# A change to a kernel

A Trainium2 kernel in raw Bass. Each change is traced through the code before it is run; then its result is given, and at the end why.

## The inputs

From the reference program:

~~~python
kernel_name = 'mk_decoder_postln_d2_seqx_r4_7a6aaf'
~~~

The reference program's inputs, by name, type and shape:

~~~text
x: float32 [8, 256, 256]
ctx_1024: float32 [8, 256, 256]
itok_BxSx64_0_2047: int32 [8, 256, 64]
mask_SxS_bc0: bool [256, 256]
L0_attn_w_qkv: float32 [768, 256]
L0_attn_w_o: float32 [256, 256]
L0_xattn_Wq: float32 [256, 256]
L0_xattn_Wk: float32 [256, 256]
L0_xattn_Wv: float32 [256, 256]
L0_xattn_hist_W: float32 [256, 512]
L0_xattn_hist_b: float32 [512]
L0_xattn_hist_ln_g: float32 [512]
L0_xattn_hist_ln_b: float32 [512]
L0_xattn_ctx_W1: float32 [512, 128]
L0_xattn_ctx_b1: float32 [128]
L0_xattn_ctx_W2: float32 [128, 1]
L0_xattn_ctx_b2: float32 [1]
L0_xattn_kg_W1: float32 [512, 256]
L0_xattn_kg_b1: float32 [256]
L0_xattn_kg_ln_g: float32 [256]
L0_xattn_kg_ln_b: float32 [256]
L0_xattn_kg_W2: float32 [256, 144]
L0_xattn_kg_b2: float32 [144]
L0_xattn_proj_W: float32 [256, 256]
L0_xattn_proj_b: float32 [256]
L0_ffn_norm1_w: float32 [256]
L0_ffn_norm2_w: float32 [256]
L0_ffn_Wq: float32 [256, 256]
L0_ffn_Wdkv: float32 [128, 256]
L0_ffn_Wuk: float32 [256, 128]
L0_ffn_Wuv: float32 [256, 128]
L0_ffn_Wo: float32 [256, 256]
L0_ffn_ln_g: float32 [128]
L0_ffn_ln_b: float32 [128]
L0_ffn_gate_w: float32 [4, 256]
L0_ffn_gate_b: float32 [4]
L0_ffn_W1: float32 [4, 1024, 256]
L0_ffn_b1: float32 [4, 1024]
L0_ffn_W2: float32 [4, 256, 1024]
L0_ffn_b2: float32 [4, 256]
L1_attn_qkv_w: float32 [768, 256]
L1_attn_qkv_b: float32 [768]
L1_attn_w1w: float32 [64, 256]
L1_attn_w2w: float32 [64, 256]
L1_attn_r1w: float32 [64, 256]
L1_attn_r2w: float32 [64, 256]
L1_attn_memv_w: float32 [256, 256]
L1_attn_memv_b: float32 [256]
L1_attn_memg_w: float32 [16, 256]
L1_attn_memg_b: float32 [16]
L1_attn_mem_scale: float32 [16]
L1_attn_iter_mix: float32 []
L1_attn_out_w: float32 [256, 256]
L1_attn_out_b: float32 [256]
L1_attn_decay_logits: float32 [16]
L1_xattn_W_q: float32 [256, 256]
L1_xattn_W_kv_down: float32 [128, 256]
L1_xattn_W_kv_up: float32 [512, 128]
L1_xattn_W_out: float32 [256, 256]
L1_ffn_W_Q: float32 [256, 256]
L1_ffn_W_K: float32 [256, 256]
L1_ffn_W_O: float32 [256, 256]
L1_ffn_W_inv: float32 [256, 256]
L1_ffn_V_fwd: float32 [8, 256, 64]
L1_ffn_W_fwd: float32 [8, 256, 64]
L1_ffn_U_fwd: float32 [8, 256, 64]
L1_ffn_b_fwd: float32 [8, 256]
L1_ffn_V_inv: float32 [8, 256, 64]
L1_ffn_W_inv_exp: float32 [8, 256, 64]
L1_ffn_U_inv: float32 [8, 256, 64]
L1_ffn_b_inv: float32 [8, 256]
L1_ffn_router_w1: float32 [256, 256]
L1_ffn_router_b1: float32 [256]
L1_ffn_router_w2: float32 [8, 256]
L1_ffn_router_b2: float32 [8]
L1_ffn_alpha_bi: float32 []
L1_ffn_expert_bias: float32 [8]
~~~

## The kernel

This version passes the check below. Parts that the changes do not touch are left out, as marked.

~~~python
from contextlib import ExitStack
from dataclasses import dataclass
import numpy as np
import concourse.bass as bass
from concourse import mybir
F32 = mybir.dt.float32
BF16 = mybir.dt.bfloat16
I32 = mybir.dt.int32
ALU = mybir.AluOpType
ACT = mybir.ActivationFunctionType
AX = mybir.AxisListType
P = 128
B, T, D = 8, 256, 256
# ... lines 14 to 18 left out
NE, HID = 4, 1024
# ... lines 20 to 64 left out
class Steps:
    def __init__(self, eng, own, count=None):
        self.eng, self.own, self.count, self.open = eng, own, {} if count is None else count, {}
    def post(self, ins, sem=None):
        sem = self.own if sem is None else sem
        n = self.count.get(sem.name, 0) + 1
        self.count[sem.name] = n
# ... lines 72 to 78 left out
class Ring:
    def __init__(self, banks, full, free):
        self.banks, self.full, self.free, self.filled, self.taken = banks, full, free, 0, 0
    def claim(self, pe):
        i, n = self.filled % len(self.banks), self.filled // len(self.banks)
        if n:
            pe.wait_ge(self.free[i], n)
        return self.banks[i]
    def fill(self, ins):
        ins.then_inc(self.full[self.filled % len(self.banks)], 1)
        self.filled += 1
    def moved(self, pe):
        for i in range(len(self.banks)):
            n = (self.filled - i + len(self.banks) - 1) // len(self.banks)
            if n:
                pe.wait_ge(self.free[i], n)
    def take(self, eng):
        i = self.taken % len(self.banks)
        eng.wait_ge(self.full[i], self.taken // len(self.banks) + 1)
        return self.banks[i]
    def release(self, steps, ins):
        steps.post(ins, self.free[self.taken % len(self.banks)])
        self.taken += 1
class Bank:
    def __init__(self, bank, full, free):
        self.bank, self.full, self.free = bank, full, free
        self.filled, self.taken, self.last = {to: 0 for to in full}, {to: 0 for to in full}, None
    def moved(self, pe):
        if self.last is not None:
            pe.wait_ge(self.free[self.last], self.filled[self.last])
    def claim(self, pe):
        self.moved(pe)
        return self.bank
    def fill(self, ins, to):
        ins.then_inc(self.full[to], 1)
        self.filled[to] += 1
        self.last = to
    def take(self, eng, to):
        eng.wait_ge(self.full[to], self.taken[to] + 1)
        return self.bank
    def release(self, steps, ins, to):
        steps.post(ins, self.free[to])
        self.taken[to] += 1
# ... lines 122 to 137 left out
def decoder(nc, x, ctxT, itok, hist, lay0, lay1, const, negm, feat, gate_d, kern_d, x4_d, q_d, k_d, out):
    with ExitStack() as ctx:
# ... lines 140 to 162 left out
        arena = sb("arena", [P, LAY1_N + 9700])
# ... lines 164 to 173 left out
        def w1(name):
            a, n = LAY1_AT[name]
            return arena[:, a:a + n]
# ... lines 177 to 179 left out
        def k3(ap, k):
            return ap.rearrange("p (k n) -> p k n", k=k)
# ... lines 182 to 241 left out
        gate_s = sb("gate_s", [P, 64])
# ... lines 243 to 281 left out
        def columns(pe, bank, w, actT, m0=0):
            for m in range(2):
                for k in range(KT):
                    ins = pe.matmul(bank[:, m * T:(m + 1) * T], w[:, k, m0 + m * P:m0 + (m + 1) * P], actT[:, k, :],
                                    start=k == 0, stop=k == KT - 1)
            return ins
        def flat(ap):
            return ap.rearrange("p t d -> p (t d)")
        def two(bank, n=256):
            return bank[:, 0:2 * n].rearrange("p (a b) -> p a b", a=2)
# ... lines 292 to 300 left out
        def move(dve, st, ring, dst):
            bank = ring.take(dve)
            ring.release(st, dve.tensor_copy(dst, two(bank)))
# ... lines 304 to 317 left out
        def layernorm(dve, st, w, dst, src, n, flag=None):
# ... lines 319 to 361 left out
        def move_v_act(act, sa, ring, dst):
            bank = ring.take(act)
            for t in range(TT):
                ins = act.activation(vs_diag(dst, t), head_cols(bank[:, t * D:(t + 1) * D]), ACT.Copy)
# ... lines 366 to 373 left out
        def braid(main, n_main, asides):
            done = [0] * len(asides)
            for i in range(n_main):
                if main is not None:
                    next(main)
                for j, (steps, n) in enumerate(asides):
# ... lines 380 to 387 left out
        def score_banks(mode):
            return {"conv": [SM[0], SM[1]], "near": [SM[0], SM[1], SC], "causal": [SM[0], SM[1], SC],
                    "tally": [SM[0], SM[1]], "count": [SM[0], SM[1]]}[mode]
# ... lines 391 to 398 left out
        def attention_pe(pe, mode, inst, nth, hs, KFd, between=None):
# ... lines 400 to 466 left out
            def flip_probs(s):
                n = base + s
                if mode == "count":
# ... lines 470 to 514 left out
        def scale_pe(pe, ring, inst):
# ... lines 516 to 521 left out
            ring.moved(pe)
# ... lines 523 to 527 left out
        def attention_act(act, mode, inst, hs):
# ... lines 529 to 532 left out
            def move_probs(s):
# ... lines 534 to 539 left out
                else:
                    dst, src = PS[n % 4], two(hs.flips[n % len(hs.flips)])
                act.activation(dst, src, ACT.Copy).then_inc(S("probs_moved"), 1)
            def exponentials(s):
# ... lines 544 to 548 left out
                for t in range(TT):
# ... lines 550 to 552 left out
                    if mode == "count":
# ... lines 554 to 558 left out
            for i in range(attention_slots(mode)):
# ... lines 560 to 571 left out
                if i == attention_slots(mode) - 1:
                    act.wait_ge(S("values_done"), PAIRS * (inst + 1))
                    act.activation(hs.flat_out, two(OA), ACT.Copy).then_inc(oa_free, 1)
                yield
        def mask_queries(act, src, hs, factors):
            for k in range(KT):
                for e in range(2):
                    act.activation(hs.queries[:, e, k, 1:T + 1], src[:, k, 1:T + 1], ACT.Copy,
                                   scale=factors[:, e:e + 1]).then_inc(hs.asked, 1)
        def attention_dve(dve, st, mode, inst, nth, hs, counts=None, between=None):
# ... lines 582 to 584 left out
            def mask_scores(s):
# ... lines 586 to 588 left out
                st.post(dve.tensor_tensor(AM[s % 2][:, :, 1:T + 1], two(SC), notmask[:], ALU.mult), S("masked"))
# ... lines 590 to 595 left out
            def row_max(s):
                dve.wait_ge(S("scores_ready"), base + s + 1)
                st.post(dve.tensor_reduce(negmax[:, ORDER[s], :], two(banks[s % NB]), AX.X, ALU.max, negate=True), S("max_ready"))
# ... lines 599 to 606 left out
            for i in range(attention_slots(mode)):
# ... lines 608 to 614 left out
                if mode == "count" and 1 <= i <= PAIRS:
# ... lines 616 to 624 left out
        def scale_dve(dve, st, ring, inst):
# ... lines 626 to 630 left out
            ring.release(st, dve.tensor_tensor(YT[:], two(bank), YT[:], ALU.mult))
            yield
        def idle(n):
            for _ in range(n):
                yield
# ... lines 636 to 663 left out
        rows_of = [nc.dram_tensor(f"rows{g}", ((3 * q.room + q.tiles) * P, D), F32, kind="Internal").ap() for g, q in enumerate(GROUPED)]
# ... lines 665 to 671 left out
        AWR = [Z[0:g1 - g0, i, :] for i, (g0, g1) in enumerate(GROUPS)]
        AWS = [small[0:g1 - g0, 8 + 4 * i:12 + 4 * i] for i, (g0, g1) in enumerate(GROUPS)]
        AWC = [XT[:, 0, 128 * i:128 * i + TT * (g1 - g0) ** 2].rearrange("p (t n) -> p t n", t=TT) for i, (g0, g1) in enumerate(GROUPS)]
        CCR = [(X if i else ZT)[0:g1 - g0].rearrange("p k t -> p (k t)") for i, (g0, g1) in enumerate(GROUPS)]
# ... lines 676 to 689 left out
        with nc.Block() as block:
# ... lines 691 to 715 left out
            def _(pe):
# ... lines 717 to 733 left out
                def hidden(n):
                    ht.moved(pe)
# ... lines 736 to 786 left out
                ht.moved(pe)
                hx.moved(pe)
# ... lines 789 to 804 left out
                ring.moved(pe)
# ... lines 806 to 820 left out
                ring.moved(pe)
# ... lines 822 to 951 left out
            def _(act):
                def evict(n):
                    if n >= 2:
                        act.wait_ge(S("a1_full"), n - 1)
                    for c2 in range(2):
                        bank = ht.take(act)
                        act.activation(EHT[n % 2][:, 2 * c2:2 * c2 + 2, :], two(bank), ACT.Copy).then_inc(ht.free[c2], 1)
# ... lines 959 to 982 left out
                for j, bank in enumerate((SM[0], SM[1], SC)):
                    n = min(3, B - 3 * j) * 144
                    act.activation(KB[:, j * 432:j * 432 + n], bank[:, 0:n], ACT.Copy).then_inc(S("kb_moved"), 1)
# ... lines 986 to 992 left out
        junk = gate_s[:, 40:41]
# ... lines 994 to 1055 left out
        def open_act(act, sa, i, bp):
            yield from idle(3)
            bank = bp.take(act, "act")
            bp.release(sa, act.activation(XT[:, :, 1:T + 1], two(bank), ACT.Copy), "act")
            yield
        def open_pool(pool, i):
            yield from idle(2)
# ... lines 1063 to 1065 left out
        def open_sp(sp, i, x_next):
            yield from idle(2)
# ... lines 1068 to 1072 left out
        def keys_pe(pe, mode, i, bp):
            W = k3(w0("xqkv"), 2)
            for m in range(2):
                bp.fill(columns(pe, bp.claim(pe), W, XT[:, :, 1:T + 1], m * D), "act")
# ... lines 1077 to 1091 left out
        def keys_act(act, sa, mode, i, b, bp):
            bank = bp.take(act, "act")
            bp.release(sa, act.activation(QF[:, :, 1:T + 1], two(bank), ACT.Copy, scale=SCALE), "act")
            yield
            bank = bp.take(act, "act")
            bp.release(sa, act.activation(KF[:, :, 1:T + 1], two(bank), ACT.Copy), "act")
# ... lines 1098 to 1101 left out
            if mode == "near":
                for a in range(3):
                    act.activation(KC[:, 0, a, :], KF[:, 0, 0:T], ACT.Copy,
# ... lines 1105 to 1108 left out
        def keys_dve(dve, st, mode, i, b, bp):
# ... lines 1110 to 1129 left out
            if mode == "near":
                dve.wait_ge(NEAR.asked, 4 * i + 1)
                for j, (i0, i1) in enumerate(((0, 1), (0, 2), (1, 2))):
# ... lines 1133 to 1155 left out
        def keys_pool(pool, ps, mode, i, b):
# ... lines 1157 to 1166 left out
            yield from idle(KEYS)
# ... lines 1168 to 1203 left out
        def scaled_out_pe(pe, inst, hs, bank_of):
            pe.wait_ge(S("rinv_ready"), inst + 1)
            bank = bank_of.claim(pe)
            for t in range(TT):
                ins = pe.transpose(bank[0:H, t * P:(t + 1) * P], hs.rinv[:, t, :], ident)
            bank_of.fill(ins, "dve")
            yield
            bank = bank_of.claim(pe)
            for k in range(KT):
                ins = pe.matmul(bank[:, k * T:(k + 1) * T], k3(c("heads_on"), KT)[0:H, k, :], rT[:], start=True, stop=True)
            bank_of.fill(ins, "dve")
            yield
        def scaled_out_dve(dve, st, inst, hs, bank_of):
            bank = bank_of.take(dve, "dve")
            bank_of.release(st, dve.tensor_copy(rT[:], bank[0:H, 0:T]), "dve")
            yield
            bank = bank_of.take(dve, "dve")
            dve.wait_ge(oa_free, inst + 1)
            bank_of.release(st, dve.tensor_tensor(hs.flat_out, two(bank), hs.flat_out, ALU.mult), "dve")
# ... lines 1223 to 1235 left out
        def join_dve(dve, st, i, inst, bm):
# ... lines 1237 to 1245 left out
            bm.release(st, dve.tensor_copy(XTm, two(bank)), "dve")
            yield
        def join_pool(pool, i):
            yield from idle(2)
# ... lines 1250 to 1254 left out
        def turn_pe(pe, i, bm):
            bm.fill(row_block(pe, bm.claim(pe), XTm, k3(w0("mdkv"), 2), 0, LAT), "dve")
            yield
            for w in ("mq", "mqs"):
                bm.fill(columns(pe, bm.claim(pe), k3(w0(w), 2), XTm), "dve")
# ... lines 1260 to 1278 left out
        def turn_act(act, sm, i, bm):
            yield from idle(3)
            bank = bm.take(act, "act")
            bm.release(sm, act.activation(LT, bank[:, 0:T], ACT.Copy), "act")
# ... lines 1283 to 1285 left out
            yield from idle(2)
            if i == 0:
                act.wait_ge(S("values_clear"), 1)
            move_v_act_b(act, sm, bm, VSc)
            yield
        def turn_dve(dve, st, i, bm):
            bank = bm.take(dve, "dve")
            bm.release(st, dve.tensor_copy(lat, two(bank, LAT)), "dve")
# ... lines 1294 to 1303 left out
            def times(w, to):
                bank = bm.take(dve, "dve")
                bm.release(st, dve.tensor_tensor(to, two(bank), w.unsqueeze(1).broadcast_to([P, KT, T]), ALU.mult), "dve")
# ... lines 1307 to 1323 left out
        def turn_pool(pool, i):
            root_pool(pool, norm_m, 2 * i + 2)
            yield from idle(TURN)
# ... lines 1327 to 1344 left out
        def judge_pool(pool, i):
            yield from idle(2)
            root_pool(pool, norm_e, i + 1)
            yield
        def judge_sp(sp, i, b):
            yield from idle(2)
# ... lines 1351 to 1356 left out
        def move_v_act_b(act, sa, bank_of, dst):
            bank = bank_of.take(act, "act")
            for t in range(TT):
                ins = act.activation(vs_diag(dst, t), head_cols(bank[:, t * D:(t + 1) * D]), ACT.Copy)
                bank_of.release(sa, ins, "act") if t == TT - 1 else sa.post(ins)
# ... lines 1362 to 1381 left out
        def gate_act(act, sm, i, bg):
            bank = bg.take(act, "act")
            bg.release(sm, act.activation(ZT[:], two(bank), ACT.Copy), "act")
# ... lines 1385 to 1387 left out
        first = gate_s[:, 0:NE]
        base = gate_s[:, NE:2 * NE]
        lg = gate_s[:, 8:16].rearrange("p (t e) -> p t e", t=TT)
        top = gate_s[:, 16:18]
        place = gate_s[:, 18:20]
        spot = gate_s[:, 24:32].rearrange("p (t e) -> p t e", t=TT)
        def gate_dve(dve, st, q, i, bg):
            yield
            bank = bg.take(dve, "dve")
            bg.release(st, dve.tensor_tensor(lg, two(bank, NE), w0("gate_b").unsqueeze(1).broadcast_to([P, TT, NE]),
# ... lines 1398 to 1417 left out
            st.post(dve.tensor_tensor(spot, two(bank, NE), base.unsqueeze(1).broadcast_to([P, TT, NE]), ALU.add))
# ... lines 1419 to 1435 left out
        def route_dve(dve, st, g, q):
# ... lines 1437 to 1439 left out
            count, full, ends, more = (listing[one, NE * a:NE * a + NE] for a in range(4))
# ... lines 1441 to 1445 left out
            st.post(dve.tensor_tensor(count, base[one], first[one], ALU.subtract))
            st.post(dve.tensor_scalar(steps, iota[one, 0:K], float(P), None, ALU.mult))
            st.settle()
            st.post(dve.tensor_tensor(over, count.unsqueeze(2).broadcast_to([1, NE, K]),
# ... lines 1450 to 1546 left out
        def tile_act(act, sm, q, j, bg):
            i = (q.first_tile + j) % 2
            bank = bg.take(act, "act")
            act.activation(XST[i], bank[:, 0:D].rearrange("p (k n) -> p k n", k=KT), ACT.Copy).then_inc(S(f"turned{i}"), 1)
            bg.release(sm, act.activation(gate_s[:, 34 + i:35 + i], ones[:, 0:1], ACT.Copy), "act")
            yield
            for half in range(2):
                bank = bg.take(act, "act")
                for m in range(4):
                    f = 4 * half + m
                    ins = act.activation(HTv[i][:, f, :], bank[:, m * P:(m + 1) * P], ACT.Relu, bias=BU[i][:, f:f + 1])
                    if m < 3:
                        sm.post(ins)
                    elif half == 0:
                        bg.release(sm, ins, "act")
                    else:
                        ins.then_inc(S(f"hidden{i}"), 1)
                        bg.release(sm, act.activation(gate_s[:, 34 + i:35 + i], ones[:, 0:1], ACT.Copy), "act")
                yield
            yield
        def tile_dve(dve, st, g, q, j, bg):
# ... lines 1568 to 1578 left out
            bg.release(st, dve.memset(gate_s[:, 36 + n % 2:37 + n % 2], 0.0), "dve")
# ... lines 1580 to 1600 left out
        def finish_act(act, sm, i, bg):
# ... lines 1602 to 1604 left out
            bg.release(sm, act.activation(OT[:, :, 1:T + 1], two(bank), ACT.Copy), "act")
# ... lines 1606 to 1609 left out
            act.activation(FS[:], two(bank), ACT.Copy).then_inc(S("fs_ready"), 1)
            bg.release(sm, act.activation(junk, ones[:, 0:1], ACT.Copy), "act")
            yield
            yield
        def finish_dve(dve, st, i, bg):
# ... lines 1615 to 1630 left out
            bg.release(st, dve.memset(gate_s[:, 32:33], 0.0), "dve")
# ... lines 1632 to 1671 left out
        def layer0_programs(block, mode, x_of, out_of, b_of):
# ... lines 1673 to 1678 left out
            def group_of(i):
                return next(g for g, q in enumerate(groups) if i in q.batches)
# ... lines 1681 to 1688 left out
            def schedule(attend, do):
# ... lines 1690 to 1708 left out
                def chains(*plans):
                    braid(None, max(slots(plan) for plan in plans), beside(*plans))
                chains((("open", 0), ("keys", 0)))
                near(0, (("open", 1),))
                chains((("keys", 1),), (("join", 0),))
# ... lines 1714 to 1727 left out
                chains((("turn", 7),), (("judge", 6), ("gate", 6, "p")), (("tiles", 1, 1, 3),))
                fine(7, (("tiles", 1, 3, 7, 2, "g"),), (("tiles", 1, 4, 7, 2, "m"),))
                chains((("judge", 7), ("gate", 7, "p")), (("tiles", 1, 7, 9, 2, "g"),), (("tiles", 1, 8, 9, 2, "m"),))
                chains((("route", 2),))
                chains((("finish", 3, "p"), ("finish", 4, "p"), ("finish", 5, "p")), (("tiles", 2, 0, 7, 2, "g"),),
                       (("tiles", 2, 1, 7, 2, "m"),))
                chains((("finish", 6, "p"), ("finish", 7, "p")))
            @block.sync
            def _(sp):
                sp.dma_start(Xin[:], x_of(0)).then_inc(S("x_in"), 16)
                def attend(kind, i, inst):
                    yield from idle(attention_slots(kind))
                def do(what, n, *span):
# ... lines 1741 to 1751 left out
                    else:
                        yield from idle(SIZE.get(what, n))
# ... lines 1754 to 1758 left out
            def _(pe):
# ... lines 1760 to 1766 left out
                def do(what, n, *span):
# ... lines 1768 to 1784 left out
                    else:
                        yield from idle(SIZE.get(what, n))
                schedule(attend, do)
            @block.vector
            def _(dve):
# ... lines 1790 to 1795 left out
                def do(what, n, *span):
# ... lines 1797 to 1816 left out
                    else:
                        yield from idle(SIZE.get(what, n))
                schedule(attend, do)
            @block.gpsimd
            def _(pool):
                ps = Steps(pool, S("pool"))
                pool.memset(VSc, 0.0).then_inc(S("values_clear"), 1)
                def attend(kind, i, inst):
                    if kind == "causal":
                        yield from idle(attention_slots(kind))
                    else:
                        yield from near_pool(pool, ps, kind, i)
                def do(what, n, *span):
# ... lines 1830 to 1843 left out
                    elif what == "tiles":
                        yield from idle(TILE * len(range(*span[0:3])))
                    else:
                        yield from idle(SIZE.get(what, n))
                schedule(attend, do)
            @block.scalar
            def _(act):
                bp, bm, bg = (Bank(*spots[name]) for name in ("p", "m", "g"))
                posted = {}
                sp_, sm, sg = (Steps(act, S(f"act_{name}"), posted) for name in ("p", "m", "g"))
                banks, steps = {"p": bp, "m": bm, "g": bg}, {"p": sp_, "m": sm, "g": sg}
                def attend(kind, i, inst):
                    yield from attention_act(act, kind, inst, FINE if kind == "causal" else NEAR)
                def do(what, n, *span):
# ... lines 1858 to 1861 left out
                    elif what == "turn":
                        yield from turn_act(act, sm, n, bm)
# ... lines 1864 to 1871 left out
                    elif what == "join":
                        yield from idle(JOIN)
                    else:
                        yield from idle(SIZE.get(what, n))
# ... lines 1876 to 1891 left out
        with nc.Block() as block:
# ... lines 1893 to 1918 left out
            def _(dve):
# ... lines 1920 to 1982 left out
                for g in range(3):
                    st.post(dve.tensor_scalar(outer[:, 2 * g:2 * g + 2, :], two(SMs[g]), dec, None, ALU.mult))
# ... lines 1985 to 2006 left out
                st.post(dve.tensor_tensor(w1("r2b"), w1("r2b"), w1("eb"), ALU.add))
# ... lines 2008 to 2017 left out
            def turn_square(name):
                def pe_part(pe, bank):
                    for k in range(2):
                        for t in range(2):
                            ins = pe.transpose(bank[:, k * 256 + t * P:k * 256 + (t + 1) * P],
                                               k3(w1(name), 2)[:, t, k * P:(k + 1) * P], ident)
                    return ins
                def act_part(act, bank):
                    return act.activation(turned[name][:], two(bank), ACT.Copy)
                return pe_part, act_part
            def turn_back(br, half):
                def pe_part(pe, bank):
                    for m in range(4):
                        ins = pe.transpose(bank[:, m * P:(m + 1) * P], k3(w1(f"fU{br}"), 4)[:, m, half * P:(half + 1) * P], ident)
                    return ins
                def act_part(act, bank):
                    return act.activation(back_halves[br][half], bank[:], ACT.Copy)
                return pe_part, act_part
            def turn_biases():
                def pe_part(pe, bank):
                    for br in range(2):
                        for k in range(2):
                            n = 2 * br + k
                            pe.transpose(bank[:, n * KE:(n + 1) * KE], k3(w1("b8"), 2)[0:KE, br, k * P:(k + 1) * P],
                                         ident[0:KE, 0:KE])
                    for k in range(2):
                        ins = pe.transpose(bank[:, 256 + k * P:256 + (k + 1) * P], w1("memv_b")[:, k * P:(k + 1) * P], ident)
                    return ins
                def act_part(act, bank):
                    act.activation(bT, bank[:, 0:32], ACT.Copy)
                    return act.activation(mT, bank[:, 256:512].rearrange("p (c n) -> p c n", c=2), ACT.Copy)
                return pe_part, act_part
            def product_half(left, right, to, m):
# ... lines 2051 to 2054 left out
                def act_part(act, bank):
                    return act.activation(to[:, m, :], bank[:], ACT.Copy)
                return pe_part, act_part
            def product_square(left, right, to):
# ... lines 2059 to 2064 left out
                def act_part(act, bank):
                    return act.activation(to, two(bank), ACT.Copy)
                return pe_part, act_part
            def product_back(br, half):
                def pe_part(pe, bank):
                    for j in range(2):
                        m = 2 * half + j
                        for c_ in range(2):
                            ins = pe.matmul(bank[:, j * D:(j + 1) * D], back_halves[br][c_][:, m * P:(m + 1) * P],
                                            k3(w1("fO"), 2)[:, c_, :], start=c_ == 0, stop=c_ == 1)
                    return ins
                def act_part(act, bank):
                    to = k3(w1(f"fU{br}"), 4)[:, 2 * half:2 * half + 2, :]
                    if br:
                        return act.activation(to, two(bank), ACT.Copy, scale=w1("alpha"))
                    return act.activation(to, two(bank), ACT.Copy)
                return pe_part, act_part
            def product_biases():
                def pe_part(pe, bank):
                    for br in range(2):
                        for k in range(2):
                            n = 2 * br + k
                            ins = pe.matmul(bank[0:KE, br * D:(br + 1) * D], bT[:, n * KE:(n + 1) * KE], k3(w1("fO"), 2)[:, k, :],
                                            start=k == 0, stop=k == 1)
                    return ins
                def act_part(act, bank):
                    b8 = k3(w1("b8"), 2)
                    act.activation(b8[0:KE, 0, :], bank[0:KE, 0:D], ACT.Copy)
                    return act.activation(b8[0:KE, 1, :], bank[0:KE, D:2 * D], ACT.Copy, scale=w1("alpha")[0:KE, :])
                return pe_part, act_part
            def product_memory_bias():
                def pe_part(pe, bank):
                    for k in range(2):
                        ins = pe.matmul(bank[:, 0:D], mT[:, k, :], k3(w1("outw"), 2)[:, k, :], start=k == 0, stop=k == 1)
                    return ins
                def act_part(act, bank):
                    return act.activation(w1("memv_b"), bank[:, 0:D], ACT.Copy)
                return pe_part, act_part
            def weight(name):
                return k3(w1(name), 2)
# ... lines 2105 to 2126 left out
            def fold_act(act):
                for u, (_, both, (_, act_part)) in enumerate(folds):
# ... lines 2129 to 2166 left out
        PD = [work[:, 5636 + i * 1024:6660 + i * 1024].rearrange("p (k t) -> p k t", k=4) for i in range(2)]
# ... lines 2168 to 2171 left out
        XC = big[:, 0:512].rearrange("p (k t) -> p k t", k=2)
# ... lines 2173 to 2179 left out
        qkb_masked = gate_s[:, 0:4]
# ... lines 2181 to 2183 left out
        GROUPS_HOT = TT * NI // 8
        HOT_FIRST, HOT_REST, FEED_FIRST, FEED_PART = 10, GROUPS_HOT + 3 - 10, 2, 8
# ... lines 2186 to 2189 left out
        def start_pe(pe, i, ba):
            pe.wait_ge(S(f"x_in{i % 2}"), 16 * (i // 2 + 1))
            ba.fill(turn(pe, ba.claim(pe), X1s[i % 2]), "act")
            yield
            W = k3(w1("qkv"), 2)
            for m in range(2):
                ba.fill(columns(pe, ba.claim(pe), W, XN, m * D), "act")
                yield
            def biased_rows(w, n0, bias, to):
                bank = ba.claim(pe)
# ... lines 2200 to 2204 left out
                ba.fill(ins, to)
            biased_rows(W, 2 * D, w1("qkv_b")[0:1, 2 * D:3 * D], "act")
            yield
            biased_rows(k3(w1("memv"), 2), 0, w1("memv_b")[0:1, :], "dve")
            yield
        def start_act(act, sa, i, ba):
            bank = ba.take(act, "act")
            ba.release(sa, act.activation(XN, two(bank), ACT.Copy), "act")
            yield
            bank = ba.take(act, "act")
# ... lines 2215 to 2222 left out
            ba.release(sa, act.activation(gate_s[:, 8:9], gate_s[:, 9:10], ACT.Copy), "act")
            yield
            bank = ba.take(act, "act")
            for k in range(KT):
                ins = act.activation(K_tally[:, k, :], bank[:, k * T:(k + 1) * T], ACT.Identity,
                                     bias=w1("qkb")[:, 2 + k:3 + k])
                ba.release(sa, ins, "act") if k else sa.post(ins)
            yield
            move_v_act_b(act, sa, ba, VS)
            yield
            yield
        def start_dve(dve, st, i, ba):
            yield from idle(4)
            bank = ba.take(dve, "dve")
            Xi = X1s[i % 2]
            for t in range(TT):
                ins = dve.scalar_tensor_tensor(Xi[:, t, :], bank[:, t * D:(t + 1) * D], Gt[:, t, i:i + 1], Xi[:, t, :],
                                               ALU.mult, ALU.add)
                ba.release(st, ins, "dve") if t else st.post(ins)
            st.settle()
            st.post(dve.tensor_tensor(Xi[:], Xi[:], w1("out_b").unsqueeze(1).broadcast_to([P, TT, D]), ALU.add), S("biased"))
            yield
        def middle_pe(pe, i, bj):
            yield from scaled_out_pe(pe, tally_inst(i), TALLY, bj)
            pe.wait_ge(S("biased"), i + 1)
            bj.fill(summed(pe, bj.claim(pe), X1s[i % 2], YT, k3(w1("outw"), 2)), "dve")
            yield
            pe.wait_ge(S("x2_ready"), TT * (i + 1))
            bj.fill(turn(pe, bj.claim(pe), X2r[i % 2]), "dve")
            yield
        def middle_dve(dve, st, i, bj):
            yield from scaled_out_dve(dve, st, tally_inst(i), TALLY, bj)
            bank = bj.take(dve, "dve")
            layernorm(dve, st, norm_a, token_tiles(X2r[i % 2]), tiles(bank), i + 1, S("x2_ready"))
            st.settle()
            bj.release(st, dve.memset(gate_s[:, 10:11], 0.0), "dve")
            yield
            bank = bj.take(dve, "dve")
            bj.release(st, dve.tensor_copy(XTc, two(bank)), "dve")
            yield
        def middle_pool(pool, i):
            yield from idle(2)
# ... lines 2265 to 2267 left out
        def ask_pe(pe, i, bj):
            pe.wait_ge(S("ctx_in"), 16 * (i + 1))
            bank = bj.claim(pe)
            for k in range(KT):
                ins = pe.matmul(bank[:, 0:T], k3(w1("ydown"), 2)[:, k, :], CT[:, k, :], start=k == 0, stop=k == 1)
            bj.fill(ins, "dve")
            yield
            bj.fill(columns(pe, bj.claim(pe), k3(w1("yq"), 2), XTc), "act")
            yield
            bank = bj.claim(pe)
            for m in range(2):
                ins = pe.matmul(bank[:, m * T:(m + 1) * T], w1("yup")[:, m * P:(m + 1) * P], CD, start=True, stop=True)
            bj.fill(ins, "dve")
            yield
            bank = bj.claim(pe)
            for t in range(TT):
                ins = pe.matmul(bank[:, t * D:(t + 1) * D], CD[:, t * P:(t + 1) * P], w1("yup")[:, D:2 * D],
                                start=True, stop=True)
            bj.fill(ins, "act")
            yield
        def ask_dve(dve, st, i, bj):
            bank = bj.take(dve, "dve")
            st.post(dve.tensor_copy(CD, bank[:, 0:T]), S("cd_ready"))
            st.settle()
            bj.release(st, dve.memset(gate_s[:, 11:12], 0.0), "dve")
            yield
            yield
            bank = bj.take(dve, "dve")
            bj.release(st, dve.tensor_copy(K_count, two(bank)), "dve")
# ... lines 2297 to 2299 left out
        def ask_act(act, sa, i, bj):
            yield
            bank = bj.take(act, "act")
            for k in range(KT):
                for e in range(2):
                    ins = act.activation(QM_count[:, e, k, 1:T + 1], bank[:, k * T:(k + 1) * T], ACT.Copy,
# ... lines 2306 to 2308 left out
            bj.release(sa, act.activation(gate_s[:, 12:13], gate_s[:, 13:14], ACT.Copy), "act")
# ... lines 2310 to 2313 left out
            move_v_act_b(act, sa, bj, VS_count)
            yield
        def end_pe(pe, i, ba):
            yield from scaled_out_pe(pe, count_inst(i), COUNT, ba)
            ba.fill(summed(pe, ba.claim(pe), X2r[i % 2], ZT, k3(w1("yout"), 2)), "dve")
            yield
        def end_dve(dve, st, i, ba):
            yield from scaled_out_dve(dve, st, count_inst(i), COUNT, ba)
            bank = ba.take(dve, "dve")
            layernorm(dve, st, norm_e, token_tiles(Zb[i % 2]), tiles(bank), i + 1, S("z_ready"))
            st.settle()
            ba.release(st, dve.memset(gate_s[:, 14:15], 0.0), "dve")
            yield
        def end_pool(pool, i):
            yield from idle(2)
            root_pool(pool, norm_e, i + 1)
            yield
        def hot_dve(dve, st, i):
            dve.wait_ge(S("idx_in"), 16 * (i + 1))
            st.post(dve.tensor_copy(idx, idx_i), S("idx_used"))
            st.settle()
            st.post(dve.tensor_scalar(idxn, idx, 0.0, float(T), ALU.is_lt, ALU.mult))
            st.settle()
            st.post(dve.tensor_tensor(idx, idx, idxn, ALU.add))
            st.settle()
            st.post(dve.tensor_scalar(idx, idx, 0.0, float(T - 1), ALU.max, ALU.min))
            st.settle()
            yield
            for g in range(GROUPS_HOT):
                n = GROUPS_HOT * i + g
                if n >= 2:
                    dve.wait_ge(S("hot_used"), n - 1)
                t, j0 = g // 8, g % 8 * 8
                for j in range(8):
                    ins = dve.tensor_scalar(oneh[g % 2][:, j, :], iotab, idx[:, t, j0 + j:j0 + j + 1], None, ALU.is_equal)
                    st.post(ins, S("hot_ready") if j == 7 else None)
                yield
            yield
            dve.wait_ge(S("hot_used"), GROUPS_HOT * (i + 1))
            st.post(dve.tensor_copy(Cn[i % 2], two(SC)), S("tally_used"))
            st.settle()
            yield
        def hot_pe(pe, i):
            yield from idle(2)
            if i:
                pe.wait_ge(S("tally_used"), i)
            for g in range(GROUPS_HOT):
                t, j0 = g // 8, g % 8 * 8
                pe.wait_ge(S("hot_ready"), GROUPS_HOT * i + g + 1)
                for j in range(8):
                    ins = pe.matmul(SC[:, t * T:(t + 1) * T], identb[:], oneh[g % 2][:, j, :],
                                    start=j0 + j == 0, stop=j0 + j == NI - 1)
# ... lines 2366 to 2381 stand in the diff
            yield from factors(0, 0)
            yield from factors(0, 1)
            bank = bf.claim(pe)
            for br in range(2):
                for t in range(TT):
                    n = br * 2 + t
                    for k in range(KT):
                        ins = pe.matmul(bank[:, n * KE:(n + 1) * KE], HR[br][:, k, t * P:(t + 1) * P],
                                        k3(w1("r2"), 2)[:, k, :], start=k == 0, stop=k == 1)
            bf.fill(ins, "dve")
            yield
            yield from factors(1, 0)
            yield from factors(1, 1)
            pe.wait_ge(S("wts_ready"), i + 1)
            bank = bf.claim(pe)
            for n in range(4):
                ins = pe.transpose(bank[0:KE, n * P:(n + 1) * P], lg8[:, n, :], ident)
# ... lines 2399 to 2410 stand in the diff
                for br in range(2):
                    for m in range(4):
                        pe.matmul(bank[:, t * D:(t + 1) * D], PD[br][:, m, t * P:(t + 1) * P],
                                  k3(w1(f"fU{br}"), 4)[:, m, :], start=br == 0 and m == 0, stop=False)
                for br in range(2):
                    ins = pe.matmul(bank[:, t * D:(t + 1) * D], WT8[:, br, t * P:(t + 1) * P],
                                    k3(w1("b8"), 2)[0:KE, br, :], start=False, stop=br == 1)
# ... lines 2418 to 2424 stand in the diff
                for m in range(2):
                    ins = act.activation(HR[br][:, m, :], bank[:, m * T:(m + 1) * T], ACT.Gelu, bias=w1("r1b")[:, m:m + 1])
# ... lines 2427 to 2436 stand in the diff
                yield
            yield
            act.wait_ge(S("lg_shift"), i + 1)
            act.activation(lg8, lg8, ACT.Exp).then_inc(S("lg_exp"), 1)
            for n in range(2, 4):
                copy_factors(n)
# ... lines 2443 to 2449 stand in the diff
            st.settle()
            for k in range(KT):
                st.post(dve.tensor_tensor_scan(XC[:, k, :], ones[:], XF[:, k, :], 0.0, ALU.mult, ALU.add), S("cum_ready"))
            yield
            yield
            def product(n):
                dve.wait_ge(S("yw_ready"), 4 * i + n + 1)
                bank = bf.take(dve, "dve")
                bf.release(st, dve.tensor_tensor(PD[n // 2][:, n % 2 * 2:n % 2 * 2 + 2, :], two(bank), YW[n], ALU.mult), "dve")
            for n in range(2):
                yield
                product(n)
                yield
            bank = bf.take(dve, "dve")
            bf.release(st, dve.tensor_tensor(lg8, bank[:, 0:4 * KE].rearrange("p (i e) -> p i e", i=4),
                                             w1("r2b").unsqueeze(1).broadcast_to([P, 4, KE]), ALU.add), "dve")
            st.settle()
            st.post(dve.tensor_reduce(mx4[:, 0, :], lg8, AX.X, ALU.max))
            st.settle()
            st.post(dve.tensor_tensor(lg8, lg8, mx4[:, 0, :].unsqueeze(2).broadcast_to([P, 4, KE]), ALU.subtract),
                    S("lg_shift"))
            yield
            yield
            product(2)
            dve.wait_ge(S("lg_exp"), i + 1)
            st.post(dve.tensor_reduce(mx4[:, 1, :], lg8, AX.X, ALU.add))
            st.settle()
            st.post(dve.reciprocal(mx4[:, 2, :], mx4[:, 1, :]))
            st.settle()
            st.post(dve.tensor_tensor(lg8, lg8, mx4[:, 2, :].unsqueeze(2).broadcast_to([P, 4, KE]), ALU.mult),
                    S("wts_ready"))
            yield
            yield
            product(3)
            yield
            bank = bf.take(dve, "dve")
            bf.release(st, dve.tensor_copy(WT8.rearrange("e a t -> e (a t)"), bank[0:KE, :]), "dve")
# ... lines 2487 to 2496 stand in the diff
                ins = dve.scalar_tensor_tensor(Yf[:, t, :], bank[:, t * D:(t + 1) * D], w1("rn")[:, t:t + 1], Zb[i % 2][:, t, :],
                                               ALU.mult, ALU.add)
                bf.release(st, ins, "dve") if t else st.post(ins)
            st.settle()
            yield
            if i:
                dve.wait_ge(S("out_done"), 16 * i)
            layernorm(dve, st, norm_b, token_tiles(OUT), token_tiles(Yf), i + 1, S("out_ready"))
            st.settle()
            yield
        def feed_pool(pool, i):
            yield from idle(FEED_FIRST + 2 * FEED_PART - 1)
            root_pool(pool, norm_b, i + 1)
            yield
        def layer1_schedule(attend, thread):
            begun = {}
            def steps(plan):
                for what, i, n in plan:
                    if (what, i) not in begun:
# ... lines 2516 to 2518 left out
                        yield
            def beside(plans):
                return [(steps(plan), sum(n for _, _, n in plan)) for plan in plans if plan]
            def chains(*plans):
                braid(None, max(sum(n for _, _, n in plan) for plan in plans), beside(plans))
            def tally(i, *plans):
                braid(attend("tally", i, tally_inst(i)), attention_slots("tally"), beside(plans))
            def count(i, *plans):
                braid(attend("count", i, count_inst(i)), attention_slots("count"), beside(plans))
            def ended(i):
                return (("end", i, END), ("feed", i, FEED_FIRST)) if i >= 0 else ()
            def fed(i):
                return (("feed", i, FEED_PART),) if i >= 0 else ()
            def opened(i):
                return (("start", i, OPEN),) if i < B else ()
            chains(opened(0))
            tally(0, (("hot", 0, HOT_FIRST + HOT_REST),))
            chains((("middle", 0, JOIN),), opened(1))
            for i in range(1, B):
# ... lines 2538 to 2545 stand in the diff
            for name, bank in (("a", PT[1]), ("j", PJ[0]), ("f", PJ[1])):
                spots[name] = (bank, {to: S(f"{name}_full_{to}") for to in ("act", "dve")},
                               {to: S(f"{name}_free_{to}") for to in ("act", "dve")})
            @block.sync
            def _(sp):
                sp.dma_start(X1s[0][:], x4_d[1]).then_inc(S("x_in0"), 16)
                sp.dma_start(idx_i, itok[0]).then_inc(S("idx_in"), 16)
                sp.dma_start(X1s[1][:], x4_d[2]).then_inc(S("x_in1"), 16)
                sp.dma_start(CT[:], ctxT[0]).then_inc(S("ctx_in"), 16)
                for i in range(B + 2):
                    if i + 1 < B:
                        sp.wait_ge(S("idx_used"), i + 1)
                        sp.dma_start(idx_i, itok[i + 1]).then_inc(S("idx_in"), 16)
                    if i + 2 < B:
                        sp.wait_ge(S("x2_ready"), TT * (i + 1))
                        sp.dma_start(X1s[i % 2][:], x4_d[i + 3]).then_inc(S(f"x_in{i % 2}"), 16)
                    if i + 1 < B:
                        sp.wait_ge(S("cd_ready"), i + 1)
                        sp.dma_start(CT[:], ctxT[i + 1]).then_inc(S("ctx_in"), 16)
                    if i >= 2:
                        sp.wait_ge(S("out_ready"), TT * (i - 1))
                        sp.dma_start(out[i - 1], OUT[:]).then_inc(S("out_done"), 16)
                sp.wait_ge(S("idx_in"), 16 * B)
                for p in range(2):
                    sp.wait_ge(S(f"x_in{p}"), 16 * B // 2)
                sp.wait_ge(S("ctx_in"), 16 * B)
                sp.wait_ge(S("out_done"), 16 * B)
            @block.tensor
            def _(pe):
                ba, bj, bf = (Bank(*spots[name]) for name in ("a", "j", "f"))
                def attend(kind, i, inst):
                    if kind == "tally":
                        yield from attention_pe(pe, kind, inst, i, TALLY, K_tally)
                    else:
                        bj.moved(pe)
                        pe.wait_ge(S("count_masked"), i + 1)
                        yield from attention_pe(pe, kind, inst, i, COUNT, K_count)
# ... lines 2583 to 2589 stand in the diff
                ba, bj, bf = (Bank(*spots[name]) for name in ("a", "j", "f"))
                posted = {}
                st, sta, stj, stf, sth = (Steps(dve, S(name), posted) for name in ("dve", "dve_a", "dve_j", "dve_f", "dve_h"))
                st.post(dve.tensor_copy(iotab, c("iota")))
                for k in range(KT):
                    st.post(dve.tensor_tensor(qkb_masked[:, 2 * k:2 * k + 2], parq[:],
                                              w1("qkb")[:, k:k + 1].broadcast_to([P, 2]), ALU.mult), S("qkb_ready"))
                st.settle()
                def attend(kind, i, inst):
                    return attention_dve(dve, st, kind, inst, i, TALLY if kind == "tally" else COUNT, Cn[i % 2])
# ... lines 2600 to 2606 stand in the diff
                pool.memset(VS_count, 0.0).then_inc(S("count_values_clear"), 1)
                def attend(kind, i, inst):
                    return idle(attention_slots(kind))
                def thread(what, i):
                    return {"start": lambda: idle(OPEN), "middle": lambda: middle_pool(pool, i), "ask": lambda: idle(TURN),
                            "end": lambda: end_pool(pool, i), "hot": lambda: idle(HOT_FIRST + HOT_REST),
                            "feed": lambda: feed_pool(pool, i)}[what]()
                layer1_schedule(attend, thread)
            @block.scalar
            def _(act):
                ba, bj, bf = (Bank(*spots[name]) for name in ("a", "j", "f"))
                posted = {}
                sa, sj, sf = (Steps(act, S(name), posted) for name in ("act_a", "act_j", "act_f"))
                def attend(kind, i, inst):
                    return attention_act(act, kind, inst, TALLY if kind == "tally" else COUNT)
# ... lines 2622 to 2628 stand in the diff
    import concourse.bacc as bacc
    from concourse import mybir
    from concourse.bass_utils import run_bass_kernel_spmd as run
    a = {k: np.asarray(v) for k, v in inputs.items()}
    def chunks(w):
        k, n = w.shape
        return w.reshape(k // 128, 128, n).transpose(1, 0, 2).reshape(128, -1)
    def row(v, parts=128):
        return np.broadcast_to(np.reshape(v, (1, -1)), (128, v.size))
    def col(v):
        return v.reshape(-1, 128).T
    def first(w):
        z = np.zeros((128, w.shape[1]), w.dtype)
        z[:w.shape[0]] = w
        return z
    def tokens(v):
        return v.reshape(8, 2, 128, -1).transpose(0, 2, 1, 3)
    def feats(v):
        return v.transpose(0, 2, 1).reshape(8, 2, 128, 256).transpose(0, 2, 1, 3)
# ... lines 2648 to 2743 left out
~~~

## The check

Each version is built for the chip and then run in the instruction-level simulator with its race detector on. The run must end, and the outputs must be finite and agree with the reference within bounds. A version can fail by a data race, a semaphore race, a deadlock, NaN or inf, wrong values, a read of memory that it has not written, or a refusal by the build. The simulator fills memory that was never written with NaN and refuses most reads of bytes that still belong to an earlier tile.

## Change 1, to the kernel above

~~~diff
--- before.py
+++ after.py
@@ -2366,16 +2366,17 @@
                 ins.then_inc(S("hot_used"), 1)
                 yield
             yield
-        def feed_pe(pe, i, ba, bf):
+        def feed_pe(pe, i, ba, bf, bw):
             pe.wait_ge(S("z_ready"), TT * (i + 1))
             bf.fill(turn(pe, bf.claim(pe), Zb[i % 2]), "dve")
             yield
+            bf.moved(pe)
             for bank_of, name in ((ba, "r1"), (bf, "fQ")):
                 bank_of.fill(columns(pe, bank_of.claim(pe), k3(w1(name), 2), XF), "act")
             yield
             pe.wait_ge(S("cum_ready"), KT * (i + 1))
             def factors(br, j):
-                bf.fill(columns(pe, bf.claim(pe), k3(w1(f"fW{br}"), 2), XC, 2 * j * P), "act")
+                bw.fill(columns(pe, bw.claim(pe), k3(w1(f"fW{br}"), 2), XC, 2 * j * P), "act")
                 yield
                 bf.fill(columns(pe, bf.claim(pe), k3(w1(f"fV{br}"), 2), XF, 2 * j * P), "dve")
                 yield
@@ -2399,12 +2400,12 @@
             bf.fill(ins, "dve")
             yield
             for br in range(2):
-                for j in range(2):
-                    bank = bf.claim(pe)
+                for j, bank_of in enumerate((bw, bf)):
+                    bank = bank_of.claim(pe)
                     for m in range(2):
                         ins = pe.matmul(bank[:, m * T:(m + 1) * T], k3(w1("sel8"), 4)[0:KE, 2 * j + m, :], WT8[:, br, :],
                                         start=True, stop=True)
-                    bf.fill(ins, "dve")
+                    bank_of.fill(ins, "dve")
                     yield
             bank = bf.claim(pe)
             for t in range(TT):
@@ -2418,7 +2419,7 @@
             bf.fill(ins, "dve")
             yield
             yield
-        def feed_act(act, sm, i, ba, bf):
+        def feed_act(act, sm, i, ba, bf, bw):
             yield
             for br, bank_of in enumerate((ba, bf)):
                 bank = bank_of.take(act, "act")
@@ -2427,10 +2428,10 @@
                     bank_of.release(sm, ins, "act") if m else sm.post(ins)
             yield
             def copy_factors(n):
-                bank = bf.take(act, "act")
+                bank = bw.take(act, "act")
                 sm.post(act.activation(YW[n], two(bank), ACT.Copy), S("yw_ready"))
                 sm.settle()
-                bf.release(sm, act.activation(gate_s[:, 16:17], gate_s[:, 17:18], ACT.Copy), "act")
+                bw.release(sm, act.activation(gate_s[:, 16:17], gate_s[:, 17:18], ACT.Copy), "act")
             for n in range(2):
                 copy_factors(n)
                 yield
@@ -2443,7 +2444,7 @@
                 yield
                 yield
             yield from idle(7)
-        def feed_dve(dve, st, i, bf):
+        def feed_dve(dve, st, i, bf, bw):
             Yf = Yb[i % 2]
             bank = bf.take(dve, "dve")
             bf.release(st, dve.tensor_copy(XF, two(bank)), "dve")
@@ -2487,10 +2488,10 @@
             st.settle()
             yield
             for br in range(2):
-                for j in range(2):
-                    bank = bf.take(dve, "dve")
-                    bf.release(st, dve.tensor_tensor(PD[br][:, 2 * j:2 * j + 2, :], two(bank), PD[br][:, 2 * j:2 * j + 2, :],
-                                                     ALU.mult), "dve")
+                for j, bank_of in enumerate((bw, bf)):
+                    bank = bank_of.take(dve, "dve")
+                    bank_of.release(st, dve.tensor_tensor(PD[br][:, 2 * j:2 * j + 2, :], two(bank),
+                                                          PD[br][:, 2 * j:2 * j + 2, :], ALU.mult), "dve")
                     yield
             bank = bf.take(dve, "dve")
             for t in range(TT):
@@ -2538,8 +2539,8 @@
                 tally(i, (("ask", i - 1, TURN),), fed(i - 3), ended(i - 2), (("hot", i, HOT_FIRST),))
                 count(i - 1, (("middle", i, JOIN),), opened(i + 1), fed(i - 2), (("hot", i, HOT_REST),))
             chains((("ask", B - 1, TURN),), fed(B - 3), ended(B - 2))
-            count(B - 1, fed(B - 2))
-            chains(fed(B - 2), ended(B - 1))
+            count(B - 1, (("feed", B - 2, 2 * FEED_PART),))
+            chains(ended(B - 1))
             chains((("feed", B - 1, 2 * FEED_PART),))
         with nc.Block() as block:
             spots = {}
@@ -2583,7 +2584,7 @@
                 def thread(what, i):
                     return {"start": lambda: start_pe(pe, i, ba), "middle": lambda: middle_pe(pe, i, bj),
                             "ask": lambda: ask_pe(pe, i, bj), "end": lambda: end_pe(pe, i, ba),
-                            "hot": lambda: hot_pe(pe, i), "feed": lambda: feed_pe(pe, i, ba, bf)}[what]()
+                            "hot": lambda: hot_pe(pe, i), "feed": lambda: feed_pe(pe, i, ba, bf, bj if i == B - 1 else bf)}[what]()
                 layer1_schedule(attend, thread)
             @block.vector
             def _(dve):
@@ -2600,7 +2601,7 @@
                 def thread(what, i):
                     return {"start": lambda: start_dve(dve, sta, i, ba), "middle": lambda: middle_dve(dve, stj, i, bj),
                             "ask": lambda: ask_dve(dve, stj, i, bj), "end": lambda: end_dve(dve, sta, i, ba),
-                            "hot": lambda: hot_dve(dve, sth, i), "feed": lambda: feed_dve(dve, stf, i, bf)}[what]()
+                            "hot": lambda: hot_dve(dve, sth, i), "feed": lambda: feed_dve(dve, stf, i, bf, bj if i == B - 1 else bf)}[what]()
                 layer1_schedule(attend, thread)
             @block.gpsimd
             def _(pool):
@@ -2622,7 +2623,7 @@
                 def thread(what, i):
                     return {"start": lambda: start_act(act, sa, i, ba), "middle": lambda: idle(JOIN),
                             "ask": lambda: ask_act(act, sj, i, bj), "end": lambda: idle(END),
-                            "hot": lambda: idle(HOT_FIRST + HOT_REST), "feed": lambda: feed_act(act, sf, i, ba, bf)}[what]()
+                            "hot": lambda: idle(HOT_FIRST + HOT_REST), "feed": lambda: feed_act(act, sf, i, ba, bf, bj if i == B - 1 else bf)}[what]()
                 layer1_schedule(attend, thread)
 def kernel(**inputs):
     import numpy as np
~~~

### Trace

1. The hunks in order.
 - `feed_pe` gains `bw` and a `bf.moved(pe)` after the turn; the four `fW` products go to `bw`.
 - The four `sel8` products alternate `bw`, `bf`.
 - `feed_act` takes factors from `bw`.
 - `feed_dve` gains `bw`, and its `PD` multiplies alternate `bw`, `bf`.
 - The schedule's tail runs feed 6 for 16 steps beside `count(7)`, then end 7 with the start of feed 7, then 16 steps of feed 7.
 - Three `thread` tables pass `bj if i == B - 1 else bf`: bank `PJ[0]` and the `j_full_*`, `j_free_*` semaphores for batch 7 only.

2. Batches 0 to 6. Here `bw` is `bf`, so fills, takes and releases keep their order. Only `bf.moved(pe)` is new: a wait on `f_free_dve` that covers the turn's release, `bf.release(st, dve.tensor_copy(XF, two(bank)), "dve")`. Could it hang? The second trip of the old loop already waited for that value in `bf.claim`, one `columns` call later. The XF copy needs only the turn's fill, so nothing on VectorE waits for the r1 columns first. It also orders the r1 read of `XF` after its write.

3. Counts on `bj`. Per batch PE fills for "dve": two in `scaled_out_pe`, summed, turn, then CD and yup-K in `ask_pe`, giving 6; VectorE takes 4 in `middle_dve` and 2 in `ask_dve`. For "act": `yq` and the V rows, giving 2; ScalarE takes 2. After batch 7 the counts are 48 and 16 on every engine. Each engine has one `bj` object, so feed 7 continues at `j_full_act` 17 to 20 and `j_full_dve` 49, 50.

4. Are the release counts kept when the Steps object changes from `stj` to `stf`, or `sj` to `sf`? `self.count` is the shared `posted` dict on both engines, keyed by semaphore name. So `j_free_act` goes 16 to 17 and `j_free_dve` 48 to 49. Each has increments from one engine only; no wait can be met by a mixture.

5. Is `PJ[0]` busy when feed 7 takes it? Middle 7 and ask 7 precede `count(7)`, and the count attention starts with `bj.moved(pe)`. The first `bw.claim` again waits `j_free_act` >= 16, posted by the last copy of `move_v_act_b`. Earlier `count(i - 1)` runs beside middle on `bj`, so the count attention does not use that bank. Closed.

6. Feed 7 by hand. PE: fW00 on j, fV00 on f; fW01 on j (waits `j_free_act` 17), fV01 on f; r2 on f; then fW10, fV10, fW11, fV11. ScalarE: copies 0 and 1, then `lg_shift`, `Exp`, copies 2 and 3. VectorE: products 0, 1, r2 and `lg_shift`, product 2, `lg_exp`, `wts_ready`, product 3, `WT8`.
 fW11 waits for copy 2, which waits for `lg_shift`, which needs r2, already filled on f. fV11 waits for product 2, which needs `yw_ready` 31 from copy 2. `wts_ready` needs only `Exp`. No cycle.

7. Can copy n now overwrite `YW[n]` before VectorE has read the previous batch's? Feed 6 products released `bf`; PE claimed `bf` for feed 7's turn after those releases and fills fW00 later. ScalarE waits for that fill. Within the batch, r2's `bf.claim` waits for product 1, before fW10 and fW11 are issued, so even a reuse of slots 0 and 1 by 2 and 3 would be ordered. The definition of `YW` is left out.

8. `HR`: r2 reads both halves. `bf` last held fQ for "act", and fV00's `bf.claim` waits `f_free_act`, posted by ScalarE's second `HR[1]` Gelu. fW00 no longer makes that wait, but fV00 does, ahead of r2. `HR[0]` was issued earlier on ScalarE, whose queue is strict FIFO by the Trainium skill (PSUM page).

9. The `sel8` block for batch 7: br 0 on j (dve 49) and f; br 1 on j (dve 50) and f. PE's br 1 claim of j waits `j_free_dve` 49. The final product does `bf.claim`, which waits only for the br 1, j 1 multiply. Does anything order its read of `PD[1][:, 0:2]`, whose multiply posts `j_free_dve` 50, unawaited by PE?
 That multiply is issued on VectorE immediately before the one awaited. The PSUM page gives VectorE a strict FIFO queue and fires an engine-attached increment at completion. The same form stands in `hot_dve`: only `j == 7` raises `hot_ready`, and PE then reads all eight `oneh` slices. Step 8's `HR[0]` is another case, with different semaphores. So the later completion covers the earlier write. No PE write to `PJ[0]` follows that last read.

10. Products and `PD`: the read-modify-write follows product 3 by `st.settle()` around `WT8`; the changed multiplies touch disjoint quarters. Operands: one PSUM input and one SBUF input, output in SBUF, legal on VectorE.

11. Schedule. Feed has PE segments: turn, columns, 4 for br 0, r2, 4 for br 1, WT8, 4 sel8, final, and an empty one: 18 = 2 + 16. Feed 6 starts with 2 beside ask 7 and gets 16 beside count 7. Feed 5 still finishes before it. Feed 7 gets 2 in `ended(B - 1)` and 16 after. No thread is left unfinished.

12. Could feed 6's second half block beside `count(7)`? All engines braid with the same counts, so a wait refers to the same or an earlier unit of the thread. Its `out_done` >= 96 needs stores of batches 0 to 5. SP iterations 2 to 7 issue them; iteration 6 needs at most `idx_used` 7, `cd_ready` 7 and `out_ready` 10, and 7 only `out_ready` 12. Those events precede count 7. Memory shared between second-half feed buffers and COUNT's buffers cannot be excluded, since those definitions are left out; but feed's `PD`, `lg8` and `YW` were already live beside count.

13. End 7 now runs without feed 6 between its steps. Its own waits stand, among them `rinv_ready`, `oa_free` and `ba` claims, and feed 7's turn still waits for `z_ready`. The r1 read of `XF`, formerly helped by interleaved `bf` claims, is covered by the new `bf.moved(pe)`.

14. No fault follows from the printed lines. The riskiest access is PE's read of `PD[1][:, 0:2]` after a `bf` claim only, closed by VectorE's in-order completion, the basis of `hot_ready`. What remains is overlap in omitted layouts with the tail schedule. The forecast is a pass.

Verdict before the run: it passes the check (chance of passing: 82 in 100).

### Result

The version failed with a data race.

~~~text
RaceCondition: Single-core race (core 0)
WRITE(arena) without proper synchronization with prior op READ(arena) which is PE instruction #8648, but this WRITE is only synchronized with PE instructions through #8646.
Prior Instruction I-23293 :  PE Matmult out=[dt.float32@PJ0_set+256:[[512, 128], [1, 256]]] in=[dt.float32@arena_set+23085:[[25101, 8], [1, 256]], dt.float32@arena_set+15015:[[25101, 8], [1, 128]]] start_tensor_calc=True stop_tensor_calc=True tile_size=(32, 128) tile_position=(0, 0)  update:S[j_full_dve]++1
Current Instruction I-26489 : DVE TensorCopy wait:S[f_full_dve]>=91 out=[dt.float32@arena_set+23085:[[25101, 8], [1, 512]]] in=[dt.float32@PJ1_set:[[512, 8], [1, 512]]]  update:S[f_free_dve]++1
~~~

## Trying a fix

The WRITE, I-26489, is VectorE's `WT8` copy: `f` gets 12 "dve" fills a batch, so `f_full_dve` 91 = 7 * 12 + 7 is batch 7's transpose fill. The READ, PE #8648, fills `j_full_dve` from `PJ0` + 256: batch 7's first `sel8` product, br 0, m 1. #8646 is then the last `WT8` transpose. Formerly that product's `bf.claim(pe)` waited for the copy's `f_free_dve`. With `enumerate((bw, bf))`, its claim of `bj` waits only for copy 3's `j_free_act` 20, so PE may read old `WT8`. Step 9 missed this. PE needs the wait on `bf` before both products; `bf.moved(pe)` supplies exactly it and keeps the alternation. The r1 line already has such a wait; `cum_ready` guards fW00's `XC`, and every other `sel8` product follows this wait.

~~~diff
--- before.py
+++ after.py
@@ -2400,4 +2400,5 @@
             bf.fill(ins, "dve")
             yield
+            bf.moved(pe)
             for br in range(2):
                 for j, bank_of in enumerate((bw, bf)):
~~~

PE now waits for the `WT8` copy's release before any `sel8` product. The copy needs only the transposes already issued, so no cycle arises, and no count changes. In batches 0 to 6 the wait repeats the following claim. What may still show is a later fault in batch 7: the final product reads `PD[1][:, 0:2]` behind the awaited last multiply, which VectorE's order covers, or an overlap in an omitted layout. Both look unlikely. Chance of passing: 90 in 100.

The patched version passed the check.

The run confirms that the wait on `bf` removes the reported race and that no later fault shows; a chip was not tried. The patch cures the fault. It gives up none of the bank alternation: in batch 7 the added wait holds the first `sel8` product only for data that it reads, and in batches 0 to 6 the next claim makes the same wait. The pass also includes the read of `PD[1][:, 0:2]` from step 9.

## Why change 1 failed

The rule is in the code: `Bank.moved`, which `claim` calls, waits only for the last release of its own bank. Before the change, the first `bf.claim(pe)` of the loop thus covered the operand copied out of that bank as well. A chip can be harmed: the Trainium skill (the big-picture page) calls unsynced concurrent access to the same memory a real hazard, and PE could multiply by batch 6's weights (not run).

The trace in hindsight. Step 9 is where the fault was missed, though what it says of `PD` holds. It tests only the second claim of `bj` and the late read of `PD[1][:, 0:2]`, and never asks who writes `WT8` before the first `sel8` matmul. The printed `bf.release(st, dve.tensor_copy(WT8.rearrange("e a t -> e (a t)"), bank[0:KE, :]), "dve")` and `pe.wait_ge(self.free[self.last], self.filled[self.last])` in `Bank.moved` together show the hole.

Step 8 asked the right question of `HR`, where a later `bf.claim` still precedes r2. For `WT8` the first `bf.claim` comes only after the first two `sel8` matmuls. Step 10's `st.settle()` around `WT8` holds VectorE, not PE. Step 6 stopped its order at `WT8` and checked for cycles only. Its sentence that `wts_ready` needs only `Exp` is too narrow, since `product(2)` comes before it on VectorE and needs copy 2; this adds no cycle.

Step 14 is false where it says that no fault follows from the printed lines and that only overlap in omitted layouts remains, and it named the wrong access as riskiest. The patched version leaves that access as it was and passes. The counts 48, 16, 49 and 50 in step 3 stand.

To carry over. When a product moves to another bank, list every operand whose readiness was implied by the old bank's claim, and for each find what still orders its write before the first read, or add a wait. Here the claim of `bf` carried the `WT8` copy as well as the bank's own reuse.
